# A change to a kernel

A Trainium2 kernel in raw Bass. Each change is traced through the code before it is run; then its result is given, and at the end why.

## The inputs

From the reference program:

~~~python
kernel_name = 'mk_adj_preln_d4_adj_256_01d9a2'
~~~

The reference program's inputs, by name, type and shape:

~~~text
x: float32 [4096, 256]
adj: int32 [4096, 4096]
L0_gnn_W: float32 [256, 256]
L0_gnn_a_src: float32 [256, 1]
L0_gnn_a_dst: float32 [256, 1]
L0_gnn_W_bcdt: float32 [256, 384]
L0_gnn_b_bcdt: float32 [384]
L0_gnn_abp_w: float32 [128, 256]
L0_gnn_abp_b: float32 [256]
L0_gnn_cp_w: float32 [128, 1]
L0_gnn_cp_b: float32 [1]
L0_gnn_W_hz: float32 [256, 1024]
L0_gnn_b_hz: float32 [1024]
L0_gnn_out_w: float32 [512, 256]
L0_gnn_out_b: float32 [256]
L0_gnn_fe1_w: float32 [256, 512]
L0_gnn_fe1_b: float32 [512]
L0_gnn_fe_ln_g: float32 [512]
L0_gnn_fe_ln_b: float32 [512]
L0_gnn_fe2_w: float32 [512, 256]
L0_gnn_fe2_b: float32 [256]
L0_gnn_A: float32 [128]
L0_gnn_D: float32 [1]
L0_gnn_g1_w: float32 [512, 512]
L0_gnn_g1_b: float32 [512]
L0_gnn_g_ln_g: float32 [512]
L0_gnn_g_ln_b: float32 [512]
L0_gnn_g2_w: float32 [512, 256]
L0_gnn_g2_b: float32 [256]
L0_gnn_ln_g: float32 [256]
L0_gnn_ln_b: float32 [256]
L1_gnn_W: float32 [256, 256]
L1_gnn_b: float32 [256]
L2_gnn_W: float32 [256, 256]
L2_gnn_a: float32 [512, 1]
L3_gnn_Wq: float32 [256, 256]
L3_gnn_Wk: float32 [256, 256]
L3_gnn_Wv: float32 [256, 256]
~~~

## The kernel

This version passes the check below. Parts that the changes do not touch are left out, as marked.

~~~python
import math
from contextlib import ExitStack
import concourse.bass as bass
from concourse import mybir
F32 = mybir.dt.float32
F16 = mybir.dt.float16
BF16 = mybir.dt.bfloat16
U8 = mybir.dt.uint8
I32 = mybir.dt.int32
ALU = mybir.AluOpType
ACT = mybir.ActivationFunctionType
AX_X = mybir.AxisListType.X
ds = bass.ds
P = 128
N = 4096
D = 256
T = N // P
R = 4
G = T // R
GW = R * P
K = D // P
S = 128
# ... lines 23 to 31 left out
class Steps:
    def __init__(self, sem):
        self.sem, self.base = sem, START
    def plan(self, *stages):
        self.first, self.per, self.made = {}, 0, 0
        for name, n in stages:
            self.first[name] = self.per
            self.per += n
    def at(self, rnd, stage, i=0):
        return self.base + rnd * self.per + (self.first[stage] + i + 1)
    def before(self, rnd, stage, i=0, back=1):
        assert self.base >= back * self.per
        return self.at(rnd - back, stage, i)
    def one(self, stage, i=0):
        assert self.first[stage] + i == self.made % self.per, (stage, i, self.made % self.per)
        self.made += 1
        return 1
# ... lines 49 to 53 left out
        self.sem = sem
    def upto(self, i):
        return i + 1
# ... lines 57 to 63 left out
        at = 0
# ... lines 65 to 68 left out
    bias, at = {}, 0
# ... lines 70 to 73 left out
def build(nc, a, out):
    where, sizes, bias_at, bias_n = layout()
    top = ExitStack()
# ... lines 77 to 82 left out
    def sb(stack, name, shape, dt):
        n = sum(x.split(".")[0] == name for x in named)
        named.add(f"{name}.{n}")
        return stack.enter_context(nc.sbuf_tensor(f"{name}_{n}" if n else name, shape, dt))
    def sem(name):
        return top.enter_context(nc.semaphore(name))
    with top:
        psum = top.enter_context(nc.psum_tensor("bank", [P, 8, 512], F32))
        bank = [psum[:, i, :] for i in range(8)]
        pe_s, act_s, dve_s, pool_s = (Steps(sem(n)) for n in ("pe_done", "act_done", "dve_done", "pool_done"))
# ... lines 93 to 98 left out
        s_out = sem("out_stored")
        s_pass = [sem("dve_passed"), sem("pool_passed"), sem("pe_passed"), sem("sp_passed")]
# ... lines 101 to 112 left out
        VA = sb(top, "VA", [P, 2 * T * VW], F16)
        VB = sb(top, "VB", [P, 2 * T * VW], F16)
# ... lines 115 to 122 left out
        def w(name, k, c0=0, c1=None):
            pack, at, _, n = where[name]
            at += k * n
            c1 = n if c1 is None else c1
            return packs[pack][0][:, at + c0:at + c1], packs[pack][1][:, at + c0:at + c1]
        def products(pe, out_ap, pairs, bias=None):
            todo = []
            for (sh, sl), (mh, ml) in pairs:
                todo += [(sh, mh), (sh, ml), (sl, mh)]
            if bias is not None:
                at, n = bias_at[bias]
                todo.append((ones16[:, :], bias3[:, at:at + n]))
            for i, (st, mv) in enumerate(todo):
                last = nc.tensor.matmul(out_ap, st, mv, start=(i == 0), stop=(i == len(todo) - 1))
            return last
        def v_row(V, part, t, n=D + 1):
            return V[:, ds(t * VW + part * (T * VW), n)]
        def row(t, r, n=D):
# ... lines 141 to 146 stand in the diff
                    pe.wait_ge(*ready(r))
                last = nc.tensor.transpose(dst[:, r * P:(r + 1) * P], src(r), ident[:, :])
            return last
# ... lines 150 to 159 left out
        dense_all = sb(top, "w_dense", [P, 2 * sizes[0]], F16)
        later32 = dense_all[:, 2 * sizes[2]:4 * sizes[2]].bitcast(F32)
        vecs = dense_all[:, 4 * sizes[2]:4 * sizes[2] + 4 * D].bitcast(F32)
        s_later = sem("later_loaded")
# ... lines 164 to 168 left out
        w_gate = [sb(front, f"w_gate_{p}", [P, sizes[1]], F16) for p in ("hi", "lo")]
# ... lines 170 to 176 left out
        wh = rows_of(VB)
# ... lines 178 to 195 left out
        def opening():
            NB = bias_n // P
            with ExitStack() as mem, nc.Block() as block:
                first = [sb(mem, f"w_first_{p}", [P, K * WF], F16) for p in ("hi", "lo")]
# ... lines 200 to 203 left out
                hT = [[sb(mem, f"hT_{i}_{p}", [P, K, GW], F16) for p in ("hi", "lo")] for i in range(2)]
# ... lines 205 to 208 left out
                nb = sb(mem, "nb", [P, G * R], F32)
# ... lines 210 to 486 left out
        def first_layer():
# ... lines 488 to 497 left out
            with ExitStack() as mem, nc.Block() as block:
# ... lines 499 to 504 left out
                whT = [sb(mem, f"whT_{p}", [P, K, GW], F16) for p in ("hi", "lo")]
                hsT = [sb(mem, f"hsT_{p}", [P, K, GW], F16) for p in ("hi", "lo")]
# ... lines 507 to 509 left out
                sT = [sb(mem, f"sT_{p}", [P, HK, 2 * P], F16) for p in ("hi", "lo")]
                feT = [sb(mem, f"feT_{p}", [P, HK, 2 * P], F16) for p in ("hi", "lo")]
                cT = [sb(mem, f"cT_{p}", [P, 2 * K, GW], F16) for p in ("hi", "lo")]
# ... lines 513 to 517 left out
                ag = sb(mem, "ag", [P, R * D], F32)
                rden = sb(mem, "rden", [P, R], F32)
# ... lines 520 to 587 left out
                def _(sp):
# ... lines 589 to 604 left out
                    def load_x(f):
                        if f:
                            sp.wait_ge(s_x1, 16 * f)
                            sp.wait_ge(h_made.sem, h_made.upto(f - 1))
                        sp.dma_start(xg[:, :], a["x"][f * P:(f + 1) * P, :]).then_inc(s_x, 16)
# ... lines 610 to 1629 left out
        w_gates = sb(top, "w_gate", [P, 2 * sizes[1]], F16)
        w_gate = [w_gates[:, i * sizes[1]:(i + 1) * sizes[1]] for i in range(2)]
# ... lines 1632 to 1634 left out
        def moments(dve, g, srcs, st, mv, ve, names, ready_all=None):
# ... lines 1636 to 1643 left out
            dve.sem_inc(s_pass[0], 1)
            for r in range(R):
                nc.vector.bn_aggr(mv[:, r, :], st[:, r, :]).then_inc(dve_s.sem, dve_s.one(names[1], r))
            dve.wait_ge(dve_s.sem, dve_s.at(g, names[1], R - 1))
            nc.vector.tensor_scalar(ve[:, :], mv[:, :, 1], EPS, None, ALU.add
                                    ).then_inc(dve_s.sem, dve_s.one(names[2]))
        def inverse_root(pool, g, rstd, ve, var, stage):
            pool.wait_ge(dve_s.sem, dve_s.at(g, var))
            nc.gpsimd.tensor_tensor(rstd[:, :], ve[:, :], nhalf[:, 0:R], ALU.pow
                                    ).then_inc(pool_s.sem, pool_s.one(stage))
        def shift(dve, g, nb, mv, rstd, stage, rstage):
            dve.wait_ge(pool_s.sem, pool_s.at(g, rstage))
            nc.vector.scalar_tensor_tensor(out=nb[:, :], in0=mv[:, :, 0], scalar=-1.0, in1=rstd[:, :],
                                           op0=ALU.mult, op1=ALU.mult).then_inc(dve_s.sem, dve_s.one(stage))
# ... lines 1658 to 1676 left out
        def aggregate(V, side, slope=None, wh=None, then=None):
            weighted = slope is not None
            v_at = v_row if weighted else v_own
            with ExitStack() as mem, nc.Block() as block:
                then = then or {}
# ... lines 1682 to 1688 left out
                ag = tile("ag", [P, R * D], F32)
                rden = sb(mem, "rden", [P, R], F32)
# ... lines 1691 to 1702 left out
                work = side(mem, ag)
# ... lines 1704 to 1721 left out
                def groups(eng, quad, part, make=None, between=None, beside=None):
                    for q in range(skip, Q):
                        if make is not None:
                            make(q)
                        quad(0, q)
                    if between is not None:
                        between()
                    with eng.Fori(1, G) as g:
                        for q in range(Q):
                            quad(g, q)
                            part(eng, g - 1, q)
                    if beside is not None:
                        beside(-1)
                    for q in range(Q):
                        part(eng, G - 1, q)
                        if beside is not None:
                            beside(q)
                @block.sync
                def _(sp):
                    def quad(g, q):
                        eng, stage = (dve_q, "p32") if weighted else (act_q, "hi")
                        if not weighted and isinstance(g, int):
                            return
                        sp.wait_ge(eng.sem, eng.before(g * Q + q, stage, R - 1, MS))
                        sp.sem_inc(s_pass[3], 1)
                        sp.dma_start(mask[:, q % MS, :], mask_d[ds(g * P, P), q * (R * GW):(q + 1) * (R * GW)]
                                     ).then_inc(s_mask[q % MS], 16)
                    for i in range(MS if skip else 0):
                        sp.sem_inc(s_mask[i], 16 * len(range(i, skip, MS)))
                    groups(sp, quad, work["sync"], None, None, work.get("sync_beside"))
                    if "sync" in then:
                        then["sync"](sp)
                @block.gpsimd
                def _(pool):
                    if not weighted:
                        for x_ in streamed:
                            pool.sem_clear(x_)
                        work["pool_before"](pool)
                    with pool.Fori(0, G) as g:
                        work["pool"](pool, g)
                    work["end"](pool)
                    if "pool" in then:
                        then["pool"](pool)
                @block.scalar
                def _(act):
                    def quad(g, q):
                        if not weighted:
                            act.wait_ge(*mask_here(g, q))
                        for r in range(R):
                            if weighted:
                                act.wait_ge(dve_q.sem, dve_q.at(g * Q + q, "p32", r))
                            act.wait_ge(pe_q.sem, pe_q.before(g * Q + q, "pv", r, ring))
                            nc.scalar.copy(ph[:, slot(q, r), :], p32[:, r, :] if weighted else
                                           mask[:, q % MS, r * GW:(r + 1) * GW]
                                           ).then_inc(act_q.sem, act_q.one("hi", r))
# ... lines 1777 to 1791 left out
                    def part(act, g, q):
                        if q == late:
                            work["sums_free"](act, g)
                            for r in range(R):
                                act.wait_ge(dve_s.sem, dve_s.at(g, "rden", r))
                                nc.scalar.mul(row(ag, r), bank[r][:, 0:D], rden[:, r:r + 1]
                                              ).then_inc(act_s.sem, act_s.one("ag", r))
# ... lines 1799 to 1812 left out
                def _(dve):
                    def quad(g, q):
# ... lines 1815 to 1820 left out
                        for r in range(R):
                            dve.wait_ge(dve_q.sem, dve_q.before(n, "lo", r))
                            nc.vector.scalar_tensor_tensor(
# ... lines 1824 to 1826 left out
                                ).then_inc(dve_q.sem, dve_q.one("p32", r))
# ... lines 1828 to 1831 left out
                        for r in range(R):
                            if r == 1 and q == late and not isinstance(g, int):
                                inverse(g - 1, R - 1, R)
                            dve.wait_ge(act_q.sem, act_q.at(n, "hi", r))
                            nc.vector.tensor_tensor(pl[:, slot(q, r), :], p32[:, r, :], ph[:, slot(q, r), :],
                                                    ALU.subtract).then_inc(dve_q.sem, dve_q.one("lo", r))
# ... lines 1838 to 1844 left out
                    def inverse(g, i0, i1):
                        for i in range(i0, i1):
                            if i < R - 1:
                                dve.wait_ge(pe_r.sem, pe_r.at(g, "row", i))
                            else:
                                dve.wait_ge(pe_q.sem, pe_q.at(g * Q + (Q - 1), "pv", R - 1))
                            if i == 0:
                                dve.wait_ge(act_s.sem, act_s.before(g, "ag", R - 1))
                            nc.vector.reciprocal(rden[:, i:i + 1], bank[i][:, D:D + 1]
                                                 ).then_inc(dve_s.sem, dve_s.one("rden", i))
# ... lines 1855 to 1886 left out
                def _(pe):
                    def made(g, q, r):
                        n = g * Q + q
                        if weighted:
                            pe.wait_ge(dve_q.sem, dve_q.at(n, "lo", r))
# ... lines 1892 to 1895 left out
                        else:
                            pe.wait_ge(act_q.sem, act_q.at(n, "hi", r))
# ... lines 1898 to 1908 left out
                    def quad_by_rows(g, q):
                        for r in range(R):
                            made(g, q, r)
                        for i in range(R):
                            if q == 0:
                                pe.wait_ge(act_s.sem, act_s.before(g, "ag", i))
                            for r in range(R):
                                last = tile_row(q, r, i)
                                if i == R - 1:
                                    last.then_inc(pe_q.sem, pe_q.one("pv", r))
                            if q == Q - 1 and i < R - 1:
                                last.then_inc(pe_r.sem, pe_r.one("row", i))
                    def quad(g, q):
# ... lines 1922 to 1924 left out
                        for r in range(R):
                            made(g, q, r)
                            for i in range(R):
                                if q == 0 and r == 0:
                                    pe.wait_ge(act_s.sem, act_s.before(g, "ag", i))
                                last = tile_row(q, r, i)
                                if q * R + r == T - 1 and i < R - 1:
                                    last.then_inc(pe_r.sem, pe_r.one("row", i))
                            last.then_inc(pe_q.sem, pe_q.one("pv", r))
# ... lines 1934 to 1953 left out
                    if "pe" in then:
                        then["pe"](pe)
            loaded[0] += G * Q // MS
            for x_ in (pe_s, act_s, dve_s, pool_s, pe_r):
# ... lines 1958 to 1960 left out
        def lo(dst, src, hi_part, stage, i):
            return nc.vector.tensor_tensor(dst, src, hi_part, ALU.subtract).then_inc(dve_s.sem, dve_s.one(stage, i))
        def hi(dst, src, stage, i):
            return nc.scalar.copy(dst, src).then_inc(act_s.sem, act_s.one(stage, i))
        def normal(act, g, h, x, nb, rs, stage="h"):
            act.wait_ge(dve_s.sem, dve_s.at(g, "nb"))
            for r in range(R):
                nc.scalar.activation(row(h, r), row(x, r), ACT.Relu, bias=nb[:, r:r + 1], scale=rs[:, r:r + 1]
                                     ).then_inc(act_s.sem, act_s.one(stage, r))
# ... lines 1970 to 1984 stand in the diff
            first_in, stores = 0, stored[0]
            stored[0] += 16 * G
            wh = rows_of(VA)
            junk = sb(mem, "junk2", [P, 2 * K, D], F32)
            qk32 = sb(mem, "qk32", [P, 2, K, D], F32)
            qkT = [sb(mem, f"qkT_{p}", [P, K, 2 * D], F16) for p in ("hi", "lo")]
            own = where["Wqk"][1]
# ... lines 1992 to 1995 left out
            def sync_beside(q):
# ... lines 1997 to 2003 left out
            def dve_between():
                nc.vector.wait_ge(s_later, 16 * 4)
                for k in range(K):
                    for j in range(2):
                        nc.vector.tensor_tensor_reduce(
                            out=junk[:, 2 * k + j, :], in0=later("W2")[:, k, 0:D], in1=vecs[:, j * D:(j + 1) * D],
                            scale=1.0, scalar=0.0, op0=ALU.mult, op1=ALU.add,
                            accum_out=later("W2")[:, k, D + 1 - j:D + 2 - j]).then_inc(folded.sem, 1)
                nc.vector.wait_ge(later_hi.sem, later_hi.upto(0))
                nc.vector.tensor_tensor(w_later[1][:, 0:own], later32[:, 0:own], w_later[0][:, 0:own], ALU.subtract
                                        ).then_inc(later_lo.sem, 1)
            def pe_beside(q):
                if q == 0:
                    nc.tensor.wait_ge(s_later, 16 * 6)
                    for m in range(K):
                        for i in range(2):
                            for k in range(K):
                                at = i * D + k * P
                                last = nc.tensor.transpose(bank[m][:, at:at + P], qk32[:, i, k, m * P:(m + 1) * P],
                                                           ident[:, :])
                    last.then_inc(qk_turned.sem, 1)
                if q == 2:
                    nc.tensor.wait_ge(qkT_lo.sem, qkT_lo.upto(0))
                    for k in range(K):
                        rows = slice(k * P, (k + 1) * P)
                        last = products(nc.tensor, bank[2][:, k * D:(k + 1) * D],
# ... lines 2030 to 2032 left out
            def act_beside(q):
                if q == 1:
                    nc.scalar.wait_ge(qk_turned.sem, qk_turned.upto(0))
                    nc.scalar.copy(qkT[0][:, :, :], psum[:, 0:2, :]).then_inc(qkT_hi.sem, 1)
# ... lines 2037 to 2039 left out
            def dve_beside(q):
                if q == 1:
                    nc.vector.wait_ge(qkT_hi.sem, qkT_hi.upto(0))
                    nc.vector.tensor_tensor(qkT[1][:, :, :], psum[:, 0:2, :], qkT[0][:, :, :], ALU.subtract
# ... lines 2044 to 2047 left out
                                            w_later[0][:, own:own + K * D], ALU.subtract).then_inc(later_lo.sem, 1)
            def sync(sp, g, q):
                if q == 3:
# ... lines 2051 to 2060 stand in the diff
                pool.sem_inc(s_pass[1], 1)
# ... lines 2062 to 2085 stand in the diff
                    nc.vector.tensor_tensor(four_rows(xg), four_rows(xg),
                                            b1[:, :].unsqueeze(1).broadcast_to([P, R, D]), ALU.add
                                            ).then_inc(dve_s.sem, dve_s.one("xb"))
                    dve.wait_ge(s_xout, g * 16 + stores)
                    dve.sem_inc(s_pass[0], 1)
                    dve.wait_ge(dve_s.sem, dve_s.at(g, "xb"))
                    for j in range(2):
                        dve.wait_ge(pe_s.sem, pe_s.at(g, "lin", 2 * j + 1))
                        nc.vector.tensor_tensor(row(xo, j, 2 * D), bank[6 + j][:, :], row(xg, j, 2 * D), ALU.add
                                                ).then_inc(dve_s.sem, dve_s.one("x", j))
# ... lines 2096 to 2133 stand in the diff
                    "dve_between": dve_between, "pe_beside": pe_beside, "act_beside": act_beside,
                    "dve_beside": dve_beside}
        def finish_layer2(mem, ag, beside_sums):
            spare = dense_all[:, 2 * sizes[2]:2 * sizes[2] + 6 * R * D]
            xg = spare[:, 0:2 * R * D].bitcast(F32)
# ... lines 2139 to 2151 stand in the diff
            V = value(VA)
            def sync(sp, g, q):
                if q == 3:
# ... lines 2155 to 2166 stand in the diff
            def made_values():
                return psum[:, 6:8, :].rearrange("p b (c n) -> p (b c) n", n=D)
            def pool_part(pool, g):
                inverse_root(pool, g, rsx, vex, "xv", "rx")
                pool.wait_ge(dve_s.sem, dve_s.at(g, "x"))
                pool.sem_inc(s_pass[1], 1)
                nc.gpsimd.dma_start(x3_d[ds(g * P, P), :], xo[:, :]).then_inc(s_xout, 16)
                pool.wait_ge(dve_s.sem, dve_s.at(g, "qT"))
                pool.sem_inc(s_pass[1], 1)
                nc.gpsimd.dma_start(qT_d[ds(g * P, P), :], qT[:, :, :, :].rearrange("p a k n -> p (a k n)")
                                    ).then_inc(s_xout, 16)
            def act_part(act, g, q):
                if q == 1:
                    act.wait_ge(act_s.sem, act_s.at(g, "ag", R - 1))
                    nc.scalar.activation(e[:, :], ag[:, :], ACT.Relu, scale=-1.0).then_inc(act_s.sem, act_s.one("below"))
                    act.wait_ge(act_s.sem, act_s.at(g, "below"))
# ... lines 2183 to 2191 stand in the diff
                    hi(qT[:, 0, :, :], psum[:, 4:6, :], "qT", 0)
                    act.wait_ge(pe_s.sem, pe_s.at(g, "v", R - 1))
                    hi(own_values(0, g), made_values(), "v", 0)
            def dve_middle(dve, g, q):
                if q == 2:
                    shift(dve, g, nb, mvx, rsx, "nb", "rx")
            def dve_part(dve, g, q):
                if q == 1:
                    dve.wait_ge(act_s.sem, act_s.at(g, "ag", R - 1))
                    dve.wait_ge(s_xin, g * 16 + (first_in + 16))
                    dve.wait_ge(s_xout, g * 32 + stores)
                    nc.vector.scalar_tensor_tensor(out=xo[:, :], in0=ag[:, :], scalar=0.0, in1=xg[:, :],
                                                   op0=ALU.max, op1=ALU.add
                                                   ).then_inc(dve_s.sem, dve_s.one("pos"))
                    if isinstance(g, int):
                        beside_sums(dve)
                    dve.wait_ge(act_s.sem, act_s.at(g, "e"))
                    dve.wait_ge(dve_s.sem, dve_s.at(g, "pos"))
                    nc.vector.scalar_tensor_tensor(out=xo[:, :], in0=e[:, :], scalar=-1.0, in1=xo[:, :],
# ... lines 2211 to 2242 stand in the diff
        def fused_attention():
            pairs = T // 2
            quads = pairs // 2
# ... lines 2246 to 2250 left out
            slots = 3
# ... lines 2252 to 2260 left out
            rden = sb(top, "rden", [P, R], F32)
            held = VB[:, 0:2 * pairs * GW].bitcast(F32).rearrange("p (a t n) -> p a t n", a=pairs // 2, t=2)
            extra = w_gates[:, 0:4 * ahead * GW].bitcast(F32).rearrange("p (a t n) -> p a t n", a=ahead, t=2)
            qh = s_row[:, 0:2 * K * GW].bitcast(F16).rearrange("p (h a k n) -> p h a k n", h=2, a=2, k=K)
# ... lines 2265 to 2267 left out
            res = w_later[0][:, 0:2 * R * D].bitcast(F32)
# ... lines 2269 to 2279 left out
            s_end = sem("end_rows_stored")
            end_summed, end_inverted, end_rows = Count(sem("end_row_summed")), Count(sem("end_row_inverted")), Count(
                sem("end_row_done"))
            s_mq = [sem(f"mask_ring_loaded_{i}") for i in range(slots)]
# ... lines 2284 to 2292 left out
            def taken(n):
                return clip(n - {pairs - 1: 15, 0: 16, 1: 15}.get(n % pairs, 14))
            def lowered(n):
                return clip(n - {1: 17, 2: 17}.get(n % pairs, 16))
            def banks(u):
                b = 2 * (u % 2)
                return psum[:, b:b + 2, :]
            def mask_pair(u):
                at = (u // 2 % slots) * QW + (u % 2) * 2 * GW
                return mask[:, at:at + 2 * GW].rearrange("p (t n) -> p t n", t=2)
            def own_blocks(g):
                at = ((g * quads + g) % slots) * QW
                assert at + R * (GW + P) <= slots * QW
                return mask[:, at:at + R * (GW + P)].rearrange("p (r n) -> p r n", r=R)[:, :, 0:P]
            def four(t):
                return t.unsqueeze(1).broadcast_to([P, R, P])
            def sp_program(sp):
                def load_quad(n):
                    g, q = divmod(n, quads)
                    if n >= slots:
                        sp.wait_ge(far_made.sem, far_made.upto(2 * (n - slots) + 1))
                    else:
                        sp.wait_ge(dve_q.sem, dve_q.at(G * Q - MS + n, "p32", R - 1))
                    at = (n % slots) * QW
                    sp.dma_start(mask[:, at:at + QW], mask_d[g * P:(g + 1) * P, q * QW:(q + 1) * QW]
                                 ).then_inc(s_mq[n % slots], 16)
                def load_q(g):
                    if g >= 2:
                        sp.wait_ge(scored.sem, scored.upto((g - 1) * pairs - 1))
                    sp.wait_ge(s_xout, made_all if g == G - 1 else made_most)
                    sp.dma_start(qh[:, g % 2, :, :, :].rearrange("p a k n -> p (a k n)"),
                                 qT_d[g * P:(g + 1) * P, :]).then_inc(s_qg[g % 2], 16)
                def load_x(g):
                    if g >= 1:
                        sp.wait_ge(finished.sem, finished.upto(g - 1))
                    else:
                        sp.wait_ge(dve_q.sem, dve_q.at(G * Q - 1, "p32", R - 1))
                    sp.wait_ge(s_xout, made_all if g == G - 1 else made_most)
                    sp.dma_start(xg, x3_d[g * P:(g + 1) * P, :]).then_inc(s_xg, 16)
                load_q(0)
                for n in range(slots):
                    load_quad(n)
                load_q(1)
                load_x(0)
                for n in range(slots, G * quads):
                    load_quad(n)
                    g, q = divmod(n, quads)
                    if q == 4 and 1 <= g < G - 1:
                        load_q(g + 1)
                    if q == 6 and 2 <= g:
                        load_x(g - 1)
                load_x(G - 1)
                for r in range(R):
                    sp.wait_ge(end_rows.sem, end_rows.upto(r))
                    sp.dma_start(out[(G - 1) * P:G * P, r * D:(r + 1) * D], row(res, r)).then_inc(s_end, 16)
                sp.wait_ge(s_out, 16 * (G - 1))
                sp.wait_ge(s_end, 16 * R)
            def pool_program(pool):
                for g in range(G - 1):
                    pool.wait_ge(finished.sem, finished.upto(g))
                    pool.sem_inc(s_pass[1], 1)
                    nc.gpsimd.dma_start(out[g * P:(g + 1) * P, :], res).then_inc(s_out, 16)
            def act_steps(act):
                def far_pair(u):
                    g, p = divmod(u, pairs)
                    act.wait_ge(s_mq[u // 2 % slots], 16 * (u // 2 // slots + 1))
# ... lines 2359 to 2379 left out
                def rows_out(g):
                    act.wait_ge(inverted.sem, inverted.upto(g))
                    if g:
                        act.wait_ge(s_out, 16 * g)
                    for r in range(R):
                        nc.scalar.mul(row(res, r), bank[4 + r][:, 0:D], rden[:, r:r + 1]).then_inc(ranked.sem, 1)
                def beside(q):
                    if q < 0:
                        far_pair(0)
                        far_pair(1)
                    if 1 <= q <= 4:
                        far_pair(q + 1)
                def rest(act):
                    for n in range(head, total + depth):
                        step(n)
# ... lines 2395 to 2406 left out
            def dve_steps(dve):
                def own_entries(g):
                    own = own_blocks(g)
                    dve.wait_ge(s_mq[(g * quads + g) % slots], 16 * ((g * quads + g) // slots + 1))
# ... lines 2411 to 2459 left out
                def sums(g):
# ... lines 2461 to 2463 left out
                    nc.vector.reciprocal(rden[:, :], psum[:, 4:8, D]).then_inc(inverted.sem, 1)
                def rows(g):
                    dve.wait_ge(ranked.sem, ranked.upto(g * R + R - 1))
                    dve.wait_ge(s_xg, 16 * (g + 1))
                    nc.vector.tensor_tensor(res, res, xg, ALU.add).then_inc(finished.sem, 1)
                def end_row(r):
                    dve.wait_ge(end_summed.sem, end_summed.upto(r))
                    if r == 0:
                        dve.wait_ge(ranked.sem, ranked.upto((G - 1) * R - 1))
                        dve.wait_ge(s_xg, 16 * G)
                        dve.wait_ge(s_out, 16 * (G - 1))
                    nc.vector.reciprocal(rden[:, r:r + 1], bank[4 + r][:, D:D + 1]).then_inc(end_inverted.sem, 1)
                    dve.wait_ge(end_inverted.sem, end_inverted.upto(r))
                    nc.vector.scalar_tensor_tensor(out=row(res, r), in0=bank[4 + r][:, 0:D], scalar=rden[:, r:r + 1],
                                                   in1=row(xg, r), op0=ALU.mult, op1=ALU.add).then_inc(end_rows.sem, 1)
                def first_sums():
                    add_far(0)
                def beside(q):
                    if q < 0:
                        own_entries(0)
                    if q == 1:
                        add_far(1)
                    if q == 2:
                        take_top(1)
                        add_far(2)
                        take_top(2)
                    if q == 3:
                        add_far(3)
                    if q == 4:
                        take_top(3)
                        add_far(4)
                        take_top(4)
                def rest(dve):
                    for n in range(head, total + depth):
                        step(n)
                    for r in range(R):
                        end_row(r)
# ... lines 2501 to 2520 left out
                return first_sums, beside, rest
            def pe_steps(pe):
                def score(u):
                    g, p = divmod(u, pairs)
                    if p == 0:
                        pe.wait_ge(s_qg[g % 2], 16 * (g // 2 + 1))
                    pe.wait_ge(*((act_s.sem, act_s.at(G - 1, "ag", 2 * u + 1)) if u < 2 else
                                 (added.sem, added.upto(u - 2))))
                    if g and p == 1:
                        pe.wait_ge(coled.sem, coled.upto(g - 1))
# ... lines 2531 to 2540 stand in the diff
                    pe.wait_ge(low.sem, low.upto(u))
                    if g and p == 0:
                        pe.wait_ge(ranked.sem, ranked.upto(g * R - 1))
                    if u == 0:
                        pe.wait_ge(dve_s.sem, dve_s.at(G - 1, "v"))
                    for j in range(2):
                        t = 2 * p + j
                        for i in range(R):
                            acc = bank[4 + i][:, 0:D + 1]
                            c = slice(i * P, (i + 1) * P)
# ... lines 2551 to 2578 left out
                def beside(q):
                    if q == 1:
                        for n in range(4):
                            score(n)
                    if q == 2:
                        score(4)
                def rest(pe):
                    for n in range(head, total + depth - 2):
                        step(n)
                    end_values([total - 2, total - 1])
                def step(n):
                    g, p = divmod(n, pairs)
# ... lines 2591 to 2595 left out
                        turn(g - 1)
                    if p == 1 and 1 <= g <= G:
                        spread_row(g - 1)
                    if p != 2 and n >= depth:
                        values(n - depth)
                return beside, rest
            act_beside, act_rest = act_steps(nc.scalar)
            first_sums, dve_beside, dve_rest = dve_steps(nc.vector)
            pe_beside, pe_rest = pe_steps(nc.tensor)
            return first_sums, {"sync": sp_program, "pool": pool_program, "act": act_rest, "dve": dve_rest,
                                "pe": pe_rest, "act_beside": act_beside, "dve_beside": dve_beside,
# ... lines 2607 to 2613 stand in the diff
        aggregate(value(VB), lambda mem, ag: finish_layer2(mem, ag, lambda dve: first_sums()), 0.01, rows_of(VA), attention)
_NAMES = ["L0_gnn_W", "L0_gnn_a_src", "L0_gnn_a_dst", "L0_gnn_W_bcdt", "L0_gnn_b_bcdt", "L0_gnn_abp_w",
          "L0_gnn_abp_b", "L0_gnn_cp_w", "L0_gnn_cp_b", "L0_gnn_W_hz", "L0_gnn_b_hz", "L0_gnn_out_w",
# ... lines 2617 to 2640 left out
~~~

## The check

Each version is built for the chip and then run in the instruction-level simulator with its race detector on. The run must end, and the outputs must be finite and agree with the reference within bounds. A version can fail by a data race, a semaphore race, a deadlock, NaN or inf, wrong values, a read of memory that it has not written, or a refusal by the build. The simulator fills memory that was never written with NaN and refuses most reads of bytes that still belong to an earlier tile. The race detector takes semaphore waits and drains, with what follows from them, as order. Queue order serves between TensorE's matmuls and transposes, except in the row-tile case below; on another engine it does not order a compute instruction's write after an earlier compute instruction's read, whatever the distance. It also counts as data races, when nothing orders them, two engines on one PSUM bank and 32-partition quadrant, reads included; two matmuls from different row tiles of one tiling mode into one bank and quadrant; and two Pool instructions in which different Q7 cores both read or both write the same 16 partitions, the cores being counted from each operand's start partition. A wait on an engine's compute instruction covers its earlier compute instructions. Most reads of SBUF or PSUM bytes last written under another tensor's name are refused, padding included.

## Change 1, to the kernel above

~~~diff
--- before.py
+++ after.py
@@ -141,6 +141,8 @@
             return t[:, r * n:(r + 1) * n]
         def cols(t, k, r):
             return t[0][:, k, r * P:(r + 1) * P], t[1][:, k, r * P:(r + 1) * P]
+        def blocks(t, r, k):
+            return t[0][:, r * K + k, :], t[1][:, r * K + k, :]
         def transposes(pe, dst, src, ready=None):
             for r in range(R):
                 if ready is not None:
@@ -1970,15 +1972,18 @@
         def finish_layer1(mem, ag):
             xg = sb(mem, "xg3", [P, R * D], F32)
             xo = sb(mem, "xo1", [P, R * D], F32)
-            aT = [sb(mem, f"aT_{p}", [P, K, GW], F16) for p in ("hi", "lo")]
+            a_rows = [sb(mem, f"a_rows_{p}", [P, R * D], F16) for p in ("hi", "lo")]
+            aT = [sb(mem, f"aT_{p}", [P, R * K, P], F16) for p in ("hi", "lo")]
             h = sb(mem, "h1", [P, R * D], F32)
-            hT = [sb(mem, f"h1T_{p}", [P, K, GW], F16) for p in ("hi", "lo")]
+            h_rows = [sb(mem, f"h1_rows_{p}", [P, R * D], F16) for p in ("hi", "lo")]
+            hT = [sb(mem, f"h1T_{p}", [P, R * K, P], F16) for p in ("hi", "lo")]
+            s_aT, s_hT = sem("l1_aT_turned"), sem("l1_hT_turned")
             stx, mvx, vex, rsx = stats_tiles(mem, "x1")
             nb = sb(mem, "nb3", [P, R], F32)
-            pe_s.plan(("aT", K), ("lin", R), ("hT", K), ("wh", R))
-            act_s.plan(("ag", R), ("aT", K), ("h", R), ("hT", K), ("wh", 1))
-            dve_s.plan(("rden", R), ("aT", K), ("xb", 1), ("x", 2), ("xs", R), ("xm", R), ("xv", 1), ("nb", 1),
-                       ("hT", K), ("ds", 1))
+            pe_s.plan(("lin", R), ("wh", R))
+            act_s.plan(("ag", R), ("ah", 1), ("h", R), ("hh", 1), ("wh", 1))
+            dve_s.plan(("rden", R), ("al", 1), ("xb", 1), ("x", 2), ("xs", R), ("xm", R), ("xv", 1), ("nb", 1),
+                       ("hl", 1), ("ds", 1))
             b1 = sb(mem, "b1", [P, D], F32)
             s_b1 = sem("b1_loaded")
             pool_s.plan(("rx", 1))
@@ -2051,10 +2056,20 @@
                     sp.wait_ge(dve_s.sem, dve_s.before(g, "x", 1))
                     sp.sem_inc(s_pass[3], 1)
                     sp.dma_start(xg[:, :], x1_d[ds(g * P, P), :]).then_inc(s_xin, 16)
+                if q == 5:
+                    sp.wait_ge(dve_s.sem, dve_s.at(g, "al"))
+                    sp.sem_inc(s_pass[3], 1)
+                    for p in range(2):
+                        sp.dma_start(aT[p][:, :, :], a_rows[p][:, :], transpose=True).then_inc(s_aT, 16)
+                if q == 7:
+                    sp.wait_ge(dve_s.sem, dve_s.at(g, "hl"))
+                    sp.sem_inc(s_pass[3], 1)
+                    for p in range(2):
+                        sp.dma_start(hT[p][:, :, :], h_rows[p][:, :], transpose=True).then_inc(s_hT, 16)
             def end(pool):
                 pool.wait_ge(s_xout, stores + 16 * G)
             def sums_free(act, g):
-                act.wait_ge(pe_s.sem, pe_s.before(g, "aT", K - 1))
+                act.wait_ge(dve_s.sem, dve_s.before(g, "al"))
             def pool_part(pool, g):
                 inverse_root(pool, g, rsx, vex, "xv", "rx")
                 pool.wait_ge(dve_s.sem, dve_s.at(g, "x", 1))
@@ -2062,24 +2077,22 @@
                 nc.gpsimd.dma_start(x2_d[ds(g * P, P), :], xo[:, :]).then_inc(s_xout, 16)
             def act_part(act, g, q):
                 if q == 1:
-                    for k in range(K):
-                        act.wait_ge(pe_s.sem, pe_s.at(g, "aT", k))
-                        hi(aT[0][:, k, :], bank[4 + k][:, :], "aT", k)
+                    act.wait_ge(act_s.sem, act_s.at(g, "ag", R - 1))
+                    act.wait_ge(pe_s.sem, pe_s.before(g, "lin", R - 1))
+                    hi(a_rows[0][:, :], ag[:, :], "ah", 0)
                 if q == 4:
                     normal(act, g, h, xo, nb, rsx)
-                if q == 5:
-                    for k in range(K):
-                        act.wait_ge(pe_s.sem, pe_s.at(g, "hT", k))
-                        hi(hT[0][:, k, :], bank[4 + k][:, :], "hT", k)
+                    act.wait_ge(act_s.sem, act_s.at(g, "h", R - 1))
+                    act.wait_ge(pe_s.sem, pe_s.before(g, "wh", R - 1))
+                    hi(h_rows[0][:, :], h[:, :], "hh", 0)
                 if q == 7:
                     act.wait_ge(dve_s.sem, dve_s.at(g, "ds"))
                     nc.scalar.copy(wh[:, ds(g * (R * D), R * D)].rearrange("p (r n) -> p r n", r=R), psum[:, 4:8, 0:D]
                                    ).then_inc(act_s.sem, act_s.one("wh"))
             def dve_part(dve, g, q):
                 if q == 1:
-                    for k in range(K):
-                        dve.wait_ge(act_s.sem, act_s.at(g, "aT", k))
-                        lo(aT[1][:, k, :], bank[4 + k][:, :], aT[0][:, k, :], "aT", k)
+                    dve.wait_ge(act_s.sem, act_s.at(g, "ah"))
+                    lo(a_rows[1][:, :], ag[:, :], a_rows[0][:, :], "al", 0)
                 if q == 3:
                     dve.wait_ge(s_b1, 16)
                     dve.wait_ge(s_xin, g * 16 + (first_in + 16))
@@ -2096,38 +2109,27 @@
                     moments(dve, g, [(row(xo, r), None) for r in range(R)], stx, mvx, vex, ("xs", "xm", "xv"),
                             (dve_s.sem, dve_s.at(g, "x", 1)))
                     shift(dve, g, nb, mvx, rsx, "nb", "rx")
-                if q == 5:
-                    for k in range(K):
-                        dve.wait_ge(act_s.sem, act_s.at(g, "hT", k))
-                        lo(hT[1][:, k, :], bank[4 + k][:, :], hT[0][:, k, :], "hT", k)
+                if q == 4:
+                    dve.wait_ge(act_s.sem, act_s.at(g, "hh"))
+                    lo(h_rows[1][:, :], h[:, :], h_rows[0][:, :], "hl", 0)
                 if q == 7:
                     dve.wait_ge(pe_s.sem, pe_s.at(g, "wh", R - 1))
                     nc.vector.tensor_copy(ds_col[:, ds(g * R, R), :], psum[:, 4:8, D:D + 2]
                                           ).then_inc(dve_s.sem, dve_s.one("ds"))
             def pe_part(pe, g, q):
-                if q == 0:
+                if q == 2:
+                    pe.wait_ge(s_aT, g * 32 + 32)
                     pe.wait_ge(act_s.sem, act_s.before(g, "wh"))
-                    for k in range(K):
-                        transposes(pe, bank[4 + k], lambda r: ag[:, r * D + k * P:r * D + (k + 1) * P],
-                                   lambda r: (act_s.sem, act_s.at(g, "ag", r))
-                                   ).then_inc(pe_s.sem, pe_s.one("aT", k))
-                if q == 2:
-                    pe.wait_ge(dve_s.sem, dve_s.at(g, "aT", K - 1))
                     pe.wait_ge(later_lo.sem, later_lo.upto(0))
                     for r in range(R):
                         products(pe, bank[6 + r // 2][:, (r % 2) * D:(r % 2 + 1) * D],
-                                 [(cols(aT, k, r), w("W1", k)) for k in range(K)]
+                                 [(blocks(aT, r, k), w("W1", k)) for k in range(K)]
                                  ).then_inc(pe_s.sem, pe_s.one("lin", r))
-                if q == 4:
-                    for k in range(K):
-                        transposes(pe, bank[4 + k], lambda r: h[:, r * D + k * P:r * D + (k + 1) * P],
-                                   lambda r: (act_s.sem, act_s.at(g, "h", r))
-                                   ).then_inc(pe_s.sem, pe_s.one("hT", k))
                 if q == 6:
-                    pe.wait_ge(dve_s.sem, dve_s.at(g, "hT", K - 1))
+                    pe.wait_ge(s_hT, g * 32 + 32)
                     for r in range(R):
                         products(pe, bank[4 + r][:, 0:D + 2],
-                                 [(cols(hT, k, r), w("W2", k)) for k in range(K)]
+                                 [(blocks(hT, r, k), w("W2", k)) for k in range(K)]
                                  ).then_inc(pe_s.sem, pe_s.one("wh", r))
             return {"sync": sync, "pool": pool_part, "act": act_part, "dve": dve_part, "pe": pe_part, "end": end,
                     "sums_free": sums_free, "sync_beside": sync_beside, "pool_before": pool_before, "act_between": act_between,
@@ -2139,13 +2141,15 @@
             xo = spare[:, 2 * R * D:4 * R * D].bitcast(F32)
             e = w_gate[0][:, 0:2 * R * D].bitcast(F32)
             h = w_gate[1][:, 0:2 * R * D].bitcast(F32)
+            h_rows = [w_gate[p][:, 2 * R * D:3 * R * D] for p in range(2)]
+            s_kT = sem("l2_kT_turned")
             qT = spare[:, 4 * R * D:6 * R * D].rearrange("p (a k n) -> p a k n", a=2, k=K)
             stx, mvx, vex, rsx = stats_tiles(mem, "x2")
             nb = sb(mem, "nb4", [P, R], F32)
-            pe_s.plan(("hT", K), ("qT", K), ("v", R))
-            act_s.plan(("ag", R), ("below", 1), ("e", 1), ("h", R), ("hT", 1), ("qT", 1), ("v", 1))
+            pe_s.plan(("qT", K), ("v", R))
+            act_s.plan(("ag", R), ("below", 1), ("e", 1), ("h", R), ("hh", 1), ("qT", 1), ("v", 1))
             dve_s.plan(("rden", R), ("pos", 1), ("x", 1), ("xs", R), ("xm", R), ("xv", 1), ("nb", 1),
-                       ("hT", 1), ("qT", 1), ("v", 1))
+                       ("hl", 1), ("qT", 1), ("v", 1))
             pool_s.plan(("rx", 1))
             first_in, stores = 16 * G, stored[0]
             stored[0] += 32 * G
@@ -2155,12 +2159,20 @@
                     sp.wait_ge(dve_s.sem, dve_s.before(g, "pos"))
                     sp.sem_inc(s_pass[3], 1)
                     sp.dma_start(xg[:, :], x2_d[ds(g * P, P), :]).then_inc(s_xin, 16)
+                if q == 7:
+                    sp.wait_ge(dve_s.sem, dve_s.at(g, "hl"))
+                    sp.sem_inc(s_pass[3], 1)
+                    for p in range(2):
+                        sp.dma_start(kT[p][:, ds(g * (R * K * P), R * K * P)].rearrange("p (a n) -> p a n", n=P),
+                                     h_rows[p], transpose=True).then_inc(s_kT, 16)
             def end(pool):
                 pool.wait_ge(s_xout, stores + 32 * G)
             def sums_free(act, g):
                 act.wait_ge(dve_s.sem, dve_s.before(g, "x"))
-            def columns(t, g):
-                return t[:, :, ds(g * GW, GW)]
+            def block(p, t, k):
+                return kT[p][:, ds(t * (K * P) + k * P, P)]
+            def group_of(p, g, k):
+                return kT[p][:, ds(g * (R * K * P), R * K * P)].rearrange("p (r k n) -> p r k n", r=R, k=K)[:, :, k, :]
             def own_values(p, g):
                 at = ds(g * (R * VW) + p * (T * VW), R * VW)
                 return V[:, at].rearrange("p (r w) -> p r w", w=VW)[:, :, 0:D]
@@ -2183,9 +2195,10 @@
                     nc.scalar.activation(e[:, :], e[:, :], ACT.Exp, scale=-1.0).then_inc(act_s.sem, act_s.one("e"))
                 if q == 2:
                     normal(act, g, h, xo, nb, rsx)
-                if q == 4:
-                    act.wait_ge(pe_s.sem, pe_s.at(g, "hT", K - 1))
-                    hi(columns(kT[0], g), psum[:, 4:6, :], "hT", 0)
+                if q == 3:
+                    act.wait_ge(act_s.sem, act_s.at(g, "h", R - 1))
+                    act.wait_ge(pe_s.sem, pe_s.before(g, "qT", K - 1))
+                    hi(h_rows[0], h, "hh", 0)
                 if q == 7:
                     act.wait_ge(s_xout, g * 32 + stores)
                     act.wait_ge(pe_s.sem, pe_s.at(g, "qT", K - 1))
@@ -2211,32 +2224,25 @@
                                                    op0=ALU.add, op1=ALU.add).then_inc(dve_s.sem, dve_s.one("x"))
                     moments(dve, g, [(row(xo, r), None) for r in range(R)], stx, mvx, vex, ("xs", "xm", "xv"),
                             (dve_s.sem, dve_s.at(g, "x")))
-                if q == 4:
-                    dve.wait_ge(act_s.sem, act_s.at(g, "hT"))
-                    lo(columns(kT[1], g), psum[:, 4:6, :], columns(kT[0], g), "hT", 0)
+                if q == 3:
+                    dve.wait_ge(act_s.sem, act_s.at(g, "hh"))
+                    lo(h_rows[1], h, h_rows[0], "hl", 0)
                 if q == 7:
                     dve.wait_ge(act_s.sem, act_s.at(g, "qT"))
                     lo(qT[:, 1, :, :], psum[:, 4:6, :], qT[:, 0, :, :], "qT", 0)
                     dve.wait_ge(act_s.sem, act_s.at(g, "v"))
                     lo(own_values(1, g), made_values(), own_values(0, g), "v", 0)
             def pe_part(pe, g, q):
-                if q == 2:
+                if q == 5:
                     pe.wait_ge(dve_s.sem, dve_s.before(g, "v"))
-                    for k in range(K):
-                        transposes(pe, bank[4 + k], lambda r: h[:, r * D + k * P:r * D + (k + 1) * P],
-                                   lambda r: (act_s.sem, act_s.at(g, "h", r))
-                                   ).then_inc(pe_s.sem, pe_s.one("hT", k))
-                if q == 5:
-                    pe.wait_ge(dve_s.sem, dve_s.at(g, "hT"))
-                    c = ds(g * GW, GW)
+                    pe.wait_ge(s_kT, g * 32 + 32)
                     for m in range(K):
-                        products(pe, bank[4 + m][:, :],
-                                 [(w("Wqk", k, m * P, (m + 1) * P), (kT[0][:, k, c], kT[1][:, k, c]))
+                        products(pe, bank[4 + m].rearrange("p (r n) -> p r n", r=R),
+                                 [(w("Wqk", k, m * P, (m + 1) * P), (group_of(0, g, k), group_of(1, g, k)))
                                   for k in range(K)]).then_inc(pe_s.sem, pe_s.one("qT", m))
                     for r in range(R):
-                        c = ds(g * GW + r * P, P)
                         products(pe, bank[6 + r // 2][:, (r % 2) * D:(r % 2 + 1) * D],
-                                 [((kT[0][:, k, c], kT[1][:, k, c]), w("Wv", k)) for k in range(K)]
+                                 [((block(0, g * R + r, k), block(1, g * R + r, k)), w("Wv", k)) for k in range(K)]
                                  ).then_inc(pe_s.sem, pe_s.one("v", r))
             return {"sync": sync, "pool": pool_part, "act": act_part, "dve": dve_part, "pe": pe_part, "end": end,
                     "sums_free": sums_free, "V": V, "dve_middle": dve_middle}
@@ -2531,10 +2537,10 @@
                     if g and p == 2:
                         pe.wait_ge(rowed.sem, rowed.upto(g - 1))
                     for i in range(2):
-                        c = slice((2 * p + i) * P, (2 * p + i + 1) * P)
+                        at = (2 * p + i) * (K * P)
                         last = products(pe, bank[2 * (u % 2) + i][:, :],
-                                        [((kT[0][:, k, c], kT[1][:, k, c]), (qh[:, g % 2, 0, k, :], qh[:, g % 2, 1, k, :]))
-                                         for k in range(K)])
+                                        [((kT[0][:, at + k * P:at + (k + 1) * P], kT[1][:, at + k * P:at + (k + 1) * P]),
+                                          (qh[:, g % 2, 0, k, :], qh[:, g % 2, 1, k, :])) for k in range(K)])
                     last.then_inc(scored.sem, 1)
                 def values(u):
                     g, p = divmod(u, pairs)
@@ -2607,7 +2613,7 @@
                                 "pe_beside": pe_beside}
         aggregate(value(VB), finish_layer1)
         stream.close()
-        kT = [sb(top, f"kT_{p}", [P, K, N], F16) for p in ("hi", "lo")]
+        kT = [sb(top, f"kT_{p}", [P, T * K * P], F16) for p in ("hi", "lo")]
         arena.append(sb(top, "arena", [P, ARENA], F32))
         V = value(VA)
         first_sums, attention = fused_attention()
~~~

### Trace

1. The hunks in diff order.
 - `blocks(t, r, k)` is added; it picks block `r*K+k`.
 - `finish_layer1` tiles: `a_rows` and `h_rows` are new (two f16 [128,1024] tiles each). `aT` and `hT` become [P, R*K, P], and `s_aT`, `s_hT` are new. The stage plans lose the PE transposes and gain `ah`, `al`, `hh`, `hl`.
 - Layer 1 sync: SP issues two transposing DMAs at q 5 and two at q 7. `sums_free` waits on `al`.
 - Layer 1 ACT/DVE/PE: casts go from `ag`/`h` to rows in SBUF; PE waits for `s_aT` or `s_hT` and uses banks 4-7 only for `lin` and `wh`.
 - `finish_layer2`: `h_rows` lies in `w_gate[p][:, 2048:3072]`. `s_kT` is new, the plans change, and SP transposes into `kT` at q 7.
 - Layer 2 ACT/DVE do `hh`/`hl` at q 3; PE at q 5 waits for `s_kT` and then makes `qT` and `v`.
 - `score` reads `kT` at `(2p+i)*256 + k*128`; `kT` is now [P, 8192].

2. Layout. Row column `r*256 + k*128 + n` is `(r*2+k)*128 + n`, so block `a = r*2+k` holds rows r, slice k. `blocks` reads `r*K+k`, which matches. In layer 2 the group base is g*1024, and tile t = 4g+r starts at t*256: g=0, r=3 gives 768, g=7, r=3 gives 7936, and the last block ends at 8192. `score` uses the same numbers. The moving view [128,4,128] has 512 columns, as does the rearranged bank. The indices agree.

3. Operand rules. The transposes are 2-byte, issued from SP, have 128 partitions and go into SBUF, which fits the Trainium skill's "DMA Transpose (X-bar)" limits. All printed transposing DMAs come from SP, so there is one stream. Whether the builder takes a 3-D destination for a 2-D source is not decided by any printed line. `h_rows` needs `sizes[1]` of at least 3072; the line that sets it is left out. Layer 1 grows by 8192 bytes per partition, and no total can be formed.

4. Layer 1 reuse. Can `ah` of g=1 overwrite `a_rows[0]` while the DMA of g=0 reads it? ACT waits `pe_s.before(g, "lin", R - 1)`, and PE issued that `lin` after `pe.wait_ge(s_aT, g * 32 + 32)`: 32 at g=0, 128 at g=3, 256 at g=7. Each is the full count of two DMAs per group, so an early engine completion cannot fill it. DVE's `al` waits `ah` and inherits this, and so does the next DMA into `aT`. For `h_rows` and `hT` the chain is `wh` before → `hh` → `hl` → DMA.

5. `ag` and `h` reuse. ACT writes `ag` again after `al` of the previous group, and `al` waited for `ah`, so both readers are done. ACT writes `h` again after `nb`, which follows `hl` on DVE, and `hl` waited for `hh`. Banks 6 and 7: `lin` waits `act_s.before(g, "wh")`, and ACT's `wh` waited for `ds`. `wh` into banks 4-7 follows `s_hT` ← `hl` ← `hh` ← `h` ← `nb` ← `x`. All ordered.

6. Does SP reach its q 5 transpose while PE is held in part q 2? MS must divide Q=8 for `q % MS` to stay in step, and `dve_q.at(G * Q - MS + n, ...)` for n up to 2 must stay within 63, so MS is at least 4. With MS=4 the mask load of quad (g,5) waits for ACT's `hi` of quad (g,1), already made when ACT does part 1. The q 7 transpose needs `hi` of quad 3, made before ACT part 4. In the loop the cycle does not close. In the tail `sync_beside` now stands between; its lines are left out.

7. Layer 2 in the loop. PE is held in part(g-1,5) for `s_kT`. SP at (g,7) needs `p32` of quad (g,3), available because DVE runs its quads first. `hl` is made in DVE part(g-1,3), after ACT's `hh`, which waits for `qT` of the group before. A middle trip such as g=4 makes progress.

8. Layer 2 in the tail, G-1 = 7. On SP, `groups(sp, quad, work["sync"], ...)` runs `part(eng, G - 1, q)` for q 0 to 7, and only afterwards `then["sync"](sp)`. Part q 7 now holds `sp.wait_ge(dve_s.sem, dve_s.at(g, "hl"))` with g=7. Before the change its only tail wait was `before(g, "pos")`, a group-6 value. Who makes `hl` of group 7? DVE part(7,3), after `dve.wait_ge(act_s.sem, act_s.at(g, "hh"))`, and ACT makes `hh` in part(7,3).

9. What stands before part(7,0) on those queues? In `groups`, `beside(-1)` comes first. ACT's `beside` for `q < 0` is `far_pair(0)`, which starts with `act.wait_ge(s_mq[u // 2 % slots], 16 * (u // 2 // slots + 1))`: `s_mq[0] >= 16`. DVE's is `own_entries(0)`, with `dve.wait_ge(s_mq[(g * quads + g) % slots], ...)`: again `s_mq[0] >= 16`. The printed increment of `s_mq[0]` is `load_quad(0)` in `sp_program`, which is SP's `then["sync"]`.

10. Is there a way round? SP needs `hl`(7). `hl`(7) is in DVE part 3, behind `own_entries(0)` and also behind ACT's `hh`(7), itself behind `far_pair(0)`. Both wait for `s_mq[0]`, which SP raises only after its part 7. The ACT and DVE `groups` calls are in left-out lines, but the returned dictionary names `act_beside` and `dve_beside`. `first_sums` runs `add_far(0)` inside DVE part(7,1), which fits a far pair started before the parts. Even if `beside(-1)` were skipped, ACT's `beside(1)` runs `far_pair(2)`, waiting for `s_mq[1]`, before ACT part 3. PE's `beside(1)` runs `score(0)`, waiting for `s_qg[0]`, which `load_q(0)` raises at the same late place. Each engine takes its waits in program order, so the cycle closes on every schedule.

11. Remaining places. Pairs 0 to 4 in `beside` read tiles 0 to 9, groups 0 to 2, whose `s_kT` PE has waited for. PE at q 5 waits `v` of the group before, which frees banks 4-7. Whether `extra` over `w_gates` meets `h_rows` in the tail depends on left-out slot lines.

12. Weighing. Data order and layout hold in the printed lines. Space, `sizes[1]` and the transpose's shape form are open but have no line against them. The certain fault is the tail of layer 2: SP waits for `hl` of group 7 ahead of the mask loads that ACT and DVE need before they can make it. The forecast is a deadlock.

Verdict before the run: it deadlocks (chance of passing: 4 in 100).

### Result

The version failed with a data race.

~~~text
PsumBankConflict: PSUM bank conflict (core 0): PE WRITE(bank) and the earlier Activation READ(bank) both use PSUM bank 0, partitions 0-31, and nothing orders them: the earlier instruction is Activation instruction #1198 and engine PE is only synchronized with Activation instructions through #1196.
Prior Instruction I-13750 : ACT Activation wait:S[dve_done]>=269 out=[dt.float32@ag_1_set:[[1024, 128], [1, 256]]] in=[dt.float32@bank_set:[[4096, 128], [1, 256]], 0, dt.float32@rden_1_set:[[4, 128], [1, 1]], 0] func=ActivationFunctionType.Identity  update:S[act_done]++1
Current Instruction I-14444 :  PE Matmult wait:S[later_loaded]>=96 out=[dt.float32@bank_set:[[4096, 128], [1, 128]]] in=[dt.float32@ident_set:[[128, 128], [1, 128]], dt.float32@qk32_set:[[1024, 128], [1, 128]]] start_tensor_calc=True stop_tensor_calc=True is_transpose=True tile_size=(128, 128) tile_position=(0, 0) 
~~~

## Trying a fix

The matmul, with its wait `later_loaded` >= 96, is the first transpose of `pe_beside(0)` in layer 1, into `bank[0]`. The Activation, #1198, with `dve_done` >= 269, is the tail's `nc.scalar.mul` of `ag` row 0 from `bank[0]`; PE knows Activation only through #1196. PE's part(7,0) used to wait for every `ag` row in the `transposes` that the change removed, and `beside(0)` leaned on that. The next path, `s_aT`, comes only in part 2. A repair can order the last `ag` rows before this beside; the wait belongs there, since parts in the loop need none. `pe_beside(2)` follows `s_aT`. Steps 8 to 10 name a separate deadlock: group 7's `hl` wait on SP precedes `load_quad(0)`. That transpose moves behind the first ring loads, before `load_quad(3)`.

~~~diff
--- before.py
+++ after.py
@@ -2020,4 +2020,5 @@
             def pe_beside(q):
                 if q == 0:
+                    nc.tensor.wait_ge(act_s.sem, act_s.at(G - 1, "ag", R - 1))
                     nc.tensor.wait_ge(s_later, 16 * 6)
                     for m in range(K):
@@ -2143,5 +2144,4 @@
             h = w_gate[1][:, 0:2 * R * D].bitcast(F32)
             h_rows = [w_gate[p][:, 2 * R * D:3 * R * D] for p in range(2)]
-            s_kT = sem("l2_kT_turned")
             qT = spare[:, 4 * R * D:6 * R * D].rearrange("p (a k n) -> p a k n", a=2, k=K)
             stx, mvx, vex, rsx = stats_tiles(mem, "x2")
@@ -2160,10 +2160,6 @@
                     sp.sem_inc(s_pass[3], 1)
                     sp.dma_start(xg[:, :], x2_d[ds(g * P, P), :]).then_inc(s_xin, 16)
-                if q == 7:
-                    sp.wait_ge(dve_s.sem, dve_s.at(g, "hl"))
-                    sp.sem_inc(s_pass[3], 1)
-                    for p in range(2):
-                        sp.dma_start(kT[p][:, ds(g * (R * K * P), R * K * P)].rearrange("p (a n) -> p a n", n=P),
-                                     h_rows[p], transpose=True).then_inc(s_kT, 16)
+                if q == 7 and not isinstance(g, int):
+                    turn_keys(sp, g)
             def end(pool):
                 pool.wait_ge(s_xout, stores + 32 * G)
@@ -2341,4 +2337,5 @@
                 load_q(1)
                 load_x(0)
+                turn_keys(sp, G - 1)
                 for n in range(slots, G * quads):
                     load_quad(n)
@@ -2615,4 +2612,11 @@
         stream.close()
         kT = [sb(top, f"kT_{p}", [P, T * K * P], F16) for p in ("hi", "lo")]
+        s_kT = sem("l2_kT_turned")
+        def turn_keys(sp, g):
+            sp.wait_ge(dve_s.sem, dve_s.at(g, "hl"))
+            sp.sem_inc(s_pass[3], 1)
+            for p in range(2):
+                sp.dma_start(kT[p][:, ds(g * (R * K * P), R * K * P)].rearrange("p (a n) -> p a n", n=P),
+                             w_gate[p][:, 2 * R * D:3 * R * D], transpose=True).then_inc(s_kT, 16)
         arena.append(sb(top, "arena", [P, ARENA], F32))
         V = value(VA)
~~~

The new wait puts all four last `ag` reads before the transposes into banks 0 and 1, and ACT needs nothing from `pe_beside(0)` to make them. In layer 2, far pairs 0 to 5 use mask quads 0 to 2, now loaded before SP waits for `hl` of group 7, so the cycle opens. `s_kT` still totals 256. The main risk is `extra` over `w_gates` meeting `h_rows` in the tail, which rests on left-out lines. Chance of passing: 68 in 100.

The patched version passed the check.

The pass confirms that the `ag` wait orders banks 0 and 1, and that the whole patch ends its run; the patched version was not run on a chip. It cures the conflict. The `turn_keys` move was never tested alone, and the cycle that it opens rests partly on the left-out `groups` calls of ACT and DVE. The added wait also covers `ag` rows 2 and 3, which these transposes into banks 0 and 1 do not need: a wait for row 1 would order both banks. The deleted `transposes` waited for all four rows too. The patch also puts group 7's key transposes behind `load_q(1)` and `load_x(0)`.

## Why change 1 failed

The deciding rule comes from the check: two engines on one PSUM bank and quadrant need an order, reads included. Before the change, the per-row waits in the deleted `transposes` protected these banks in the tail; inside the loop, the wait of `quad` at q 0 for the previous group's `ag` still does. The Trainium skill's PSUM page makes the rule real on trn2: collisions give wrong reads and status 1004. Even without a same-cycle clash, PE can overwrite the sums before ACT reads them (not run).

The trace in hindsight. No step visited layer 1's `pe_beside`. Step 5 checked banks 6 and 7 against `lin` and banks 4-7 against `wh`, and ended "All ordered"; step 12 repeated "Data order and layout hold in the printed lines". The first holds for the places that step 5 lists, but the list lacks banks 0 and 1. The second is false. The trace treated the removed transposes as only a producer of `aT` and assumed that their waits served nothing else. Listing the waits that left with the block, and then following `groups` from part 0 into `beside(0)`, would have shown it.

The cycle of steps 8 to 10 is a separate matter in layer 2. The printed lines point to it, with the ACT and DVE `groups` calls left out, but no run shows it: the first version stopped at the bank conflict, and the patched version moved the wait for group 7's `hl` behind the first mask loads in the same try. Step 12 ranked it first, although layer 1 runs before layer 2, so the bank conflict is met first.

To carry over. When a block of one engine's work is removed, list the semaphore waits inside it and look at the later accesses on that queue, the ones after the loop included, for a bank or buffer whose other users only those waits had covered.
